# Reciprocal spread of both attention layers: 32-row matmuls over two PSUM banks, with the copy to SBUF in two halves

A Trainium2 kernel in raw Bass, reviewed for correctness before it was run.

## The reference

~~~python
import numpy as np
import jax
import jax.numpy as jnp
def _softmax(x, axis=-1):
    return jax.nn.softmax(x, axis=axis)
def _gelu(x):
    return jax.nn.gelu(x, approximate=True)
def _silu(x):
    return jax.nn.silu(x)
def _sigmoid(x):
    return jax.nn.sigmoid(x)
def _layernorm(x, axis=-1, eps=1e-05):
    m = jnp.mean(x, axis=axis, keepdims=True)
    v = jnp.var(x, axis=axis, keepdims=True)
    return (x - m) / jnp.sqrt(v + eps)
def _scatter_add(tgt, idx, src, axis=0):
    return tgt.at[idx].add(src)
def _segment_sum(src, seg, n):
    return jax.ops.segment_sum(src, seg, n)
kernel_name = 'mk_xattn_ffn_d2_seqx_r8_e0443e'
def setup_inputs(seed: int=0):
    np.random.seed(seed)
    _w = jnp.asarray
    def _rec_inputs():
        import jax
        import jax.numpy as jnp
        _rk = jax.random.key(seed)
        x = -0.0002928 + 1 * jax.random.normal(jax.random.fold_in(_rk, 1), (4, 512, 128), jnp.float32)
        _lenS = 512 - jax.random.randint(jax.random.fold_in(_rk, 7), (4,), 0, max(1, 512 // 4) + 1, jnp.int32)
        _lenS2 = 32 - jax.random.randint(jax.random.fold_in(_rk, 8), (4,), 0, max(1, 32 // 4) + 1, jnp.int32)
        _ctx_1024P = jax.random.normal(jax.random.fold_in(_rk, 11), (4, 16, 128), jnp.float32)
        _ctx_1024c = jax.random.dirichlet(jax.random.fold_in(_rk, 511), 0.3 * jnp.ones((16,), jnp.float32), (4, 32))
        _ctx_1024t = jnp.einsum('bsk,bkd->bsd', _ctx_1024c, _ctx_1024P)
        _ctx_1024t = _ctx_1024t * jax.lax.rsqrt(jnp.mean(jnp.square(_ctx_1024t)) + 1e-12) * 0.953939
        ctx_1024 = -1.39393e-06 + 0.999914 * (_ctx_1024t + 0.3 * jax.random.normal(jax.random.fold_in(_rk, 611), (4, 32, 128), jnp.float32))
        return (x, ctx_1024)
    x, ctx_1024 = _rec_inputs()
    def _L0_xattn_setup():
        import jax, jax.numpy as jnp
        import numpy as np
        B, SQ, SKV, D, H = (2, 256, 256, 128, 16)
        HD = D // H
        ROPE_BASE = 10000.0
        def _rope_interleaved(x):
            s, hd = (x.shape[1], x.shape[-1])
            dim = hd // 2
            freqs = jnp.exp(-jnp.arange(dim, dtype=x.dtype) * jnp.log(jnp.asarray(ROPE_BASE, x.dtype)) / dim)
            ang = jnp.arange(s, dtype=x.dtype)[:, None] * freqs[None, :]
            cos = jnp.cos(ang)[None, :, None, :]
            sin = jnp.sin(ang)[None, :, None, :]
            xe, xo = (x[..., ::2], x[..., 1::2])
            re = xe * cos - xo * sin
            ro = xe * sin + xo * cos
            return jnp.stack([re, ro], axis=-1).reshape(x.shape)
        key = jax.random.key(seed)
        ks = jax.random.split(key, 6)
        s = 1.0 / np.sqrt(D)
        return {'x_q': jax.random.normal(ks[0], (B, SQ, D), jnp.float32), 'x_kv': jax.random.normal(ks[1], (B, SKV, D), jnp.float32), 'wq': jax.random.normal(ks[2], (D, D), jnp.float32) * s, 'bq': jnp.zeros((D,), jnp.float32), 'wk': jax.random.normal(ks[3], (D, D), jnp.float32) * s, 'bk': jnp.zeros((D,), jnp.float32), 'wv': jax.random.normal(ks[4], (D, D), jnp.float32) * s, 'bv': jnp.zeros((D,), jnp.float32), 'wo': jax.random.normal(ks[5], (D, D), jnp.float32) * s, 'bo': jnp.zeros((D,), jnp.float32)}
    _L0_xattn_all = _L0_xattn_setup()
    _L0_xattn_in = {k: v for k, v in _L0_xattn_all.items() if k in ('wq', 'bq', 'wk', 'bk', 'wv', 'bv', 'wo', 'bo')}
    del _L0_xattn_all
    def _L0_ffn_setup():
        import jax, jax.numpy as jnp
        import numpy as np
        B, S, H = (4, 256, 128)
        E = 8
        GS = 2
        NG = E // GS
        F = int(H * 4 * (2.0 / 3.0))
        key = jax.random.key(seed)
        ks = jax.random.split(key, 7)
        sc_h = 1.0 / np.sqrt(H)
        sc_f = 1.0 / np.sqrt(F)
        return {'x': jax.random.normal(ks[0], (B, S, H), dtype=jnp.float32), 'Wr': jax.random.normal(ks[1], (H, E), dtype=jnp.float32) * sc_h, 'br': jnp.zeros((E,), dtype=jnp.float32), 'W_up': jax.random.normal(ks[2], (NG, H, F), dtype=jnp.float32) * sc_h, 'b_up': jax.random.normal(ks[3], (NG, F), dtype=jnp.float32) * 0.01, 'W_down': jax.random.normal(ks[4], (E, F, H), dtype=jnp.float32) * sc_f, 'b_down': jax.random.normal(ks[5], (E, H), dtype=jnp.float32) * 0.01}
    _L0_ffn_all = _L0_ffn_setup()
    _L0_ffn_in = {k: v for k, v in _L0_ffn_all.items() if k in ('Wr', 'br', 'W_up', 'b_up', 'W_down', 'b_down')}
    del _L0_ffn_all
    def _L1_xattn_setup():
        import jax, jax.numpy as jnp
        import numpy as np
        DIM = 128
        NHEADS = 8
        HEAD_DIM = DIM // NHEADS
        ROPE_BASE = 10000.0
        def _rope(t, positions):
            d = t.shape[-1]
            inv_freq = 1.0 / ROPE_BASE ** (jnp.arange(0, d, 2, dtype=jnp.float32) / d)
            freqs = positions[:, None].astype(jnp.float32) * inv_freq
            emb = jnp.concatenate([freqs, freqs], axis=-1)
            cos = jnp.cos(emb)[None, :, None, :].astype(t.dtype)
            sin = jnp.sin(emb)[None, :, None, :].astype(t.dtype)
            t1, t2 = jnp.split(t, 2, axis=-1)
            rot = jnp.concatenate([-t2, t1], axis=-1)
            return t * cos + rot * sin
        key = jax.random.key(seed)
        k1, k2, k3, k4, k5 = jax.random.split(key, 5)
        B, T, S = (2, 256, 375)
        w_std = 1.0 / np.sqrt(DIM)
        return {'x': jax.random.normal(k1, (B, T, DIM), dtype=jnp.float32), 'xmel': jax.random.normal(k2, (B, S, DIM), dtype=jnp.float32), 'Wq': jax.random.normal(k3, (DIM, DIM), dtype=jnp.float32) * w_std, 'Wkv': jax.random.normal(k4, (2 * DIM, DIM), dtype=jnp.float32) * w_std, 'Wout': jax.random.normal(k5, (DIM, DIM), dtype=jnp.float32) * w_std}
    _L1_xattn_all = _L1_xattn_setup()
    _L1_xattn_in = {k: v for k, v in _L1_xattn_all.items() if k in ('Wq', 'Wkv', 'Wout')}
    del _L1_xattn_all
    def _L1_ffn_setup():
        import jax, jax.numpy as jnp
        import numpy as np
        NUM_GEMMS = 8
        HIDDEN = 128
        INTER = 512
        key = jax.random.key(seed)
        k_x, k_w1, k_b1, k_w2, k_b2 = jax.random.split(key, 5)
        x = jax.random.normal(k_x, (8, 256, HIDDEN), dtype=jnp.float32)
        s1 = 1.0 / np.sqrt(HIDDEN)
        s2 = 1.0 / np.sqrt(INTER)
        W1 = jax.random.uniform(k_w1, (NUM_GEMMS, INTER, HIDDEN), jnp.float32, -s1, s1)
        b1 = jax.random.uniform(k_b1, (NUM_GEMMS, INTER), jnp.float32, -s1, s1)
        W2 = jax.random.uniform(k_w2, (NUM_GEMMS, HIDDEN, INTER), jnp.float32, -s2, s2)
        b2 = jax.random.uniform(k_b2, (NUM_GEMMS, HIDDEN), jnp.float32, -s2, s2)
        return {'x': x, 'W1': W1, 'b1': b1, 'W2': W2, 'b2': b2}
    _L1_ffn_all = _L1_ffn_setup()
    _L1_ffn_in = {k: v for k, v in _L1_ffn_all.items() if k in ('W1', 'b1', 'W2', 'b2')}
    del _L1_ffn_all
    return {'x': x, 'ctx_1024': ctx_1024, 'L0_xattn_wq': _L0_xattn_in['wq'], 'L0_xattn_bq': _L0_xattn_in['bq'], 'L0_xattn_wk': _L0_xattn_in['wk'], 'L0_xattn_bk': _L0_xattn_in['bk'], 'L0_xattn_wv': _L0_xattn_in['wv'], 'L0_xattn_bv': _L0_xattn_in['bv'], 'L0_xattn_wo': _L0_xattn_in['wo'], 'L0_xattn_bo': _L0_xattn_in['bo'], 'L0_ffn_Wr': _L0_ffn_in['Wr'], 'L0_ffn_br': _L0_ffn_in['br'], 'L0_ffn_W_up': _L0_ffn_in['W_up'], 'L0_ffn_b_up': _L0_ffn_in['b_up'], 'L0_ffn_W_down': _L0_ffn_in['W_down'], 'L0_ffn_b_down': _L0_ffn_in['b_down'], 'L1_xattn_Wq': _L1_xattn_in['Wq'], 'L1_xattn_Wkv': _L1_xattn_in['Wkv'], 'L1_xattn_Wout': _L1_xattn_in['Wout'], 'L1_ffn_W1': _L1_ffn_in['W1'], 'L1_ffn_b1': _L1_ffn_in['b1'], 'L1_ffn_W2': _L1_ffn_in['W2'], 'L1_ffn_b2': _L1_ffn_in['b2']}
def reference(x, ctx_1024, L0_xattn_wq, L0_xattn_bq, L0_xattn_wk, L0_xattn_bk, L0_xattn_wv, L0_xattn_bv, L0_xattn_wo, L0_xattn_bo, L0_ffn_Wr, L0_ffn_br, L0_ffn_W_up, L0_ffn_b_up, L0_ffn_W_down, L0_ffn_b_down, L1_xattn_Wq, L1_xattn_Wkv, L1_xattn_Wout, L1_ffn_W1, L1_ffn_b1, L1_ffn_W2, L1_ffn_b2):
    import jax
    import jax.numpy as jnp
    def _L0_xattn_ref(x_q, x_kv, wq, bq, wk, bk, wv, bv, wo, bo):
        import jax, jax.numpy as jnp
        import numpy as np
        B, SQ, SKV, D, H = (2, 256, 256, 128, 16)
        HD = D // H
        ROPE_BASE = 10000.0
        def _rope_interleaved(x):
            s, hd = (x.shape[1], x.shape[-1])
            dim = hd // 2
            freqs = jnp.exp(-jnp.arange(dim, dtype=x.dtype) * jnp.log(jnp.asarray(ROPE_BASE, x.dtype)) / dim)
            ang = jnp.arange(s, dtype=x.dtype)[:, None] * freqs[None, :]
            cos = jnp.cos(ang)[None, :, None, :]
            sin = jnp.sin(ang)[None, :, None, :]
            xe, xo = (x[..., ::2], x[..., 1::2])
            re = xe * cos - xo * sin
            ro = xe * sin + xo * cos
            return jnp.stack([re, ro], axis=-1).reshape(x.shape)
        b, sq, _ = x_q.shape
        skv = x_kv.shape[1]
        q = (jnp.einsum('bsd,ed->bse', x_q, wq) + bq).reshape(b, sq, H, HD)
        k = (jnp.einsum('bsd,ed->bse', x_kv, wk) + bk).reshape(b, skv, H, HD)
        v = (jnp.einsum('bsd,ed->bse', x_kv, wv) + bv).reshape(b, skv, H, HD)
        q = _rope_interleaved(q)
        k = _rope_interleaved(k)
        scores = jnp.einsum('bqhd,bkhd->bhqk', q, k) / jnp.sqrt(jnp.asarray(HD, q.dtype))
        attn = jax.nn.softmax(scores, axis=-1)
        ctx = jnp.einsum('bhqk,bkhd->bqhd', attn, v).reshape(b, sq, D)
        return jnp.einsum('bsd,ed->bse', ctx, wo) + bo
    def _L0_ffn_ref(x, Wr, br, W_up, b_up, W_down, b_down):
        import jax, jax.numpy as jnp
        import numpy as np
        B, S, H = (4, 256, 128)
        E = 8
        GS = 2
        NG = E // GS
        F = int(H * 4 * (2.0 / 3.0))
        b, s, h = x.shape
        n_tok = b * s
        k = n_tok // E
        xf = x.reshape(n_tok, h)
        logits = xf @ Wr + br
        Sm = jax.nn.softmax(logits, axis=-1)
        G_t, idx_t = jax.lax.top_k(Sm.T, k)
        G = G_t.T
        idx = idx_t.T
        tokens = xf[idx]
        group = jnp.arange(E) // GS
        Wu = W_up[group]
        bu = b_up[group]
        mid = jax.nn.silu(jnp.einsum('keh,ehf->kef', tokens, Wu) + bu)
        out = jnp.einsum('kef,efh->keh', mid, W_down) + b_down
        y = jnp.zeros_like(xf).at[idx].add(G[..., None] * out)
        return y.reshape(b, s, h)
    def _L1_xattn_ref(x, xmel, Wq, Wkv, Wout):
        import jax, jax.numpy as jnp
        import numpy as np
        DIM = 128
        NHEADS = 8
        HEAD_DIM = DIM // NHEADS
        ROPE_BASE = 10000.0
        def _rope(t, positions):
            d = t.shape[-1]
            inv_freq = 1.0 / ROPE_BASE ** (jnp.arange(0, d, 2, dtype=jnp.float32) / d)
            freqs = positions[:, None].astype(jnp.float32) * inv_freq
            emb = jnp.concatenate([freqs, freqs], axis=-1)
            cos = jnp.cos(emb)[None, :, None, :].astype(t.dtype)
            sin = jnp.sin(emb)[None, :, None, :].astype(t.dtype)
            t1, t2 = jnp.split(t, 2, axis=-1)
            rot = jnp.concatenate([-t2, t1], axis=-1)
            return t * cos + rot * sin
        B, T, C = x.shape
        S = xmel.shape[1]
        H, D = (NHEADS, C // NHEADS)
        q = (x @ Wq.T).reshape(B, T, H, D)
        kv = (xmel @ Wkv.T).reshape(B, S, 2, H, D)
        q = _rope(q, jnp.arange(T))
        k = _rope(kv[:, :, 0], jnp.arange(S))
        v = kv[:, :, 1]
        scale = (C // H) ** (-0.25)
        q = q * scale
        k = k * scale
        scores = jnp.einsum('bthd,bshd->bhts', q, k)
        attn = jax.nn.softmax(scores, axis=-1)
        out = jnp.einsum('bhts,bshd->bthd', attn, v)
        out = out.reshape(B, T, C)
        return out @ Wout.T
    def _L1_ffn_ref(x, W1, b1, W2, b2):
        import jax, jax.numpy as jnp
        import numpy as np
        NUM_GEMMS = 8
        HIDDEN = 128
        INTER = 512
        orig_shape = x.shape
        token_num = int(np.prod(orig_shape[:-1]))
        m = token_num // NUM_GEMMS
        xg = x.reshape(NUM_GEMMS, m, HIDDEN)
        h1 = jnp.einsum('gmh,goh->gmo', xg, W1) + b1[:, None, :]
        h2 = jnp.einsum('gmo,gho->gmh', h1, W2) + b2[:, None, :]
        return h2.reshape(orig_shape)
    x = x + _L0_xattn_ref(_layernorm(x, axis=-1), ctx_1024, L0_xattn_wq, L0_xattn_bq, L0_xattn_wk, L0_xattn_bk, L0_xattn_wv, L0_xattn_bv, L0_xattn_wo, L0_xattn_bo)
    x = x + _L0_ffn_ref(_layernorm(x, axis=-1), L0_ffn_Wr, L0_ffn_br, L0_ffn_W_up, L0_ffn_b_up, L0_ffn_W_down, L0_ffn_b_down)
    x = x + _L1_xattn_ref(_layernorm(x, axis=-1), ctx_1024, L1_xattn_Wq, L1_xattn_Wkv, L1_xattn_Wout)
    x = x + _L1_ffn_ref(_layernorm(x, axis=-1), L1_ffn_W1, L1_ffn_b1, L1_ffn_W2, L1_ffn_b2)
    return x
_drawn_inputs = setup_inputs
def setup_inputs(seed=0):
    import zlib
    import numpy as np
    out = dict(_drawn_inputs(seed))
    spreads = {'L0_xattn_bq': (0.0, 0.1),
     'L0_xattn_bk': (0.0, 0.444),
     'L0_xattn_bv': (0.0, 0.1),
     'L0_xattn_bo': (0.0, 0.1),
     'L0_ffn_br': (0.0, 0.1)}
    factors = {'L0_ffn_b_up': 31.069, 'L0_ffn_b_down': 8.0, 'L1_ffn_b1': 2.723, 'L1_ffn_b2': 3.125}
    for name, (base, spread) in spreads.items():
        noise = np.random.default_rng([zlib.crc32(name.encode()), seed]).standard_normal(out[name].shape)
        drawn = base * np.exp(spread * noise) if base else spread * noise
        out[name] = jnp.asarray(drawn.astype(out[name].dtype))
    for name, factor in factors.items():
        out[name] = (out[name] * factor).astype(out[name].dtype)
    return out
~~~

## The kernel before

This version passed the check below.

Parts that the change does not touch are left out, as marked.

~~~python
from contextlib import ExitStack
import numpy as np
import concourse.bass as bass
from concourse import mybir
B, SEQ, D = 4, 512, 128
KV = 32
P = 128
N_TOK = B * SEQ
TILES = N_TOK // P
TPB = SEQ // P
HEADS = (16, 8)
EXPERTS, GROUPS = 8, 4
CAP = N_TOK // EXPERTS
HALVES = CAP // P
F = int(D * 4 * (2.0 / 3.0))
FT = (F + P - 1) // P
BIAS_ROW = 96
F_LAST = BIAS_ROW
GEMMS, INTER = 8, 512
OT = INTER // P
TPG = TILES // GEMMS
BITS = 3
STEPS = 10
UPPER_STEPS = 4
FIRST_WIDE = 10
CANDS = (1 << BITS) - 1
ROW = D + EXPERTS
SLOT_B = 16
EPS = 1e-5
WARM0, WARM2 = (6, 4), 10
KEEP, KEEP_SLOTS, KEEP_ROWS = 6, 18, 12
KEEP_RAMP = 8, 8
WHILE_LN = 5
Y_BUFFERS = 4
RSQRT_AT = 3
LN_EXP = "natural_log_exp_and_others"
# ... lines 37 to 39 left out
ALU = mybir.AluOpType
ACT = mybir.ActivationFunctionType
X_AXIS = mybir.AxisListType.X
def columns(**widths):
    at, out = 0, {}
    for name, width in widths.items():
        out[name] = (at, at + width)
        at += width
    return out, at
C32, C32_W = columns(ident=P, head0=16, head1=8, four0=4, four1=4, bv=P, ones=P, vmask0=P, vmask1=P, expert=P, crow=8)
CSUM, CSUM_W = columns(sum0=P, sum1=2 * 32, spread0=4 * P, spread1=4 * P)
CSM, CSM_W = columns(tri=P, ones=P, neg0=4 * P, neg1=2 * P)
C16, C16_W = columns(iota=P, token=TILES * P, place=8 * P)
FIRST_W = C32["vmask0"][0]
W_Q, W_QS, W_K, W_KS, W_V, W_O = range(6)
# ... lines 55 to 62 left out
def build(nc, ins, out):
    with ExitStack() as ctx:
        def sb(name, shape, dt=F32):
            return ctx.enter_context(nc.sbuf_tensor(name, shape, dt))
        def sem(name):
            return ctx.enter_context(nc.semaphore(name))
        bank = [ctx.enter_context(nc.psum_tensor(f"bank{i}", [P, 512], F32)) for i in range(8)]
        TX = bank[0]
        ring = bank[1:4]
        score_bank = bank[4:6]
        ctx_bank, sum_bank = bank[6], bank[7]
        q1_bank = ctx_bank, sum_bank
        last_ctx, last_sum = ring[0], ring[1]
        w21_bank = TX, ring[2]
        fin_bank = ring[2], ctx_bank, score_bank[0], ring[0]
        dispatch = nc.dram_tensor("dispatch_rows", [N_TOK, ROW], F32).ap()
        y = [nc.dram_tensor(f"y{i}", [N_TOK, D], F32).ap() for i in range(Y_BUFFERS)]
# ... lines 80 to 85 left out
        def k32(name):
            return c32[:, C32[name][0]:C32[name][1]]
        def ksm(name):
            return csm[:, CSM[name][0]:CSM[name][1]]
        def ksum(name):
            return csum[:, CSUM[name][0]:CSUM[name][1]]
        def k16(name):
            return c16[:, C16[name][0]:C16[name][1]]
        w_att = [sb(f"w_att{a}", [P, 6, D]) for a in range(2)]
        b_col = sb("b_col", [P, 4])
# ... lines 96 to 137 left out
        probs = [probs_all[:, i, :] for i in range(4)]
        recip = sb("recip", [P, SEQ])
        recip_few = sb("recip_few", [P, P])
        att_t = [sb(f"att_t{i}", [P, SEQ]) for i in range(2)]
        logit_t = sb("logit_t", [P, SEQ])
# ... lines 143 to 190 left out
        class Attention:
            def __init__(self, a):
                self.a, self.heads = a, HEADS[a]
                self.hg = self.heads // 4
                self.cols = 4 * D // self.heads
                self.k_bank = score_bank[1 - a]
                self.v_bank = (TX, ring[2])[a]
                self.scale = float(D // self.heads) ** -0.5
                if a == 0:
# ... lines 200 to 220 left out
                self.recip_ready = sem(f"recip_ready_{a}")
                self.spread_psum = sem(f"spread_psum_{a}")
                self.spread_ready = sem(f"spread_ready_{a}")
                self.att_ready = sem(f"att_ready_{a}")
                self.out_psum = sem(f"out_psum_{a}")
# ... lines 226 to 253 left out
        def counted_parts(s):
            cut = TILES // 2 if s < UPPER_STEPS else FIRST_WIDE
            return slice(0, cut), slice(cut, TILES)
        def tok(ap):
            return ap.rearrange("(p t) d -> p t d", t=TILES)
        def wait_tokens_early(engine, n, b, j=TPB - 1):
            on_dve = 1 + n // 2
# ... lines 261 to 271 left out
        def _(sp):
            def get(dst, src, name):
                sp.dma_start(dst, src).then_inc(load[name], 16)
            def get_x(b):
                get(x_in[:, TPB * b:TPB * (b + 1), :], ins["x"][:, TPB * b:TPB * (b + 1), :], f"x{b}")
# ... lines 277 to 301 left out
            for b in range(B):
                span = slice(TPB * b, TPB * (b + 1))
                wait_tokens_late(sp, 1, b)
                sp.dma_start(tok(dispatch)[:, span, 0:D], xn[:, span, :]).then_inc(dispatched[0], 16)
# ... lines 306 to 312 left out
            for b in range(B):
                span = slice(TPB * b, TPB * (b + 1))
                sp.dma_start(y_back[i][:, span, :], tok(y[i])[:, span, :]).then_inc(y_loaded[b], 16)
            for b in range(B):
# ... lines 317 to 322 left out
        def pe_transpose_context(pe, L):
            pe.wait_ge(load["ctx"], 16)
            pe.wait_ge(load["c32_first"], 16)
            nc.tensor.transpose(score_bank[0][:, 0:P], ctx_rows[:, :], k32("ident")).then_inc(L.ctx_psum, 1)
        def pe_project_keys(pe, L):
            W = w_att[L.a]
            pe.wait_ge(load[f"w_att{L.a}"], 16)
            pe.wait_ge(att[0].ctx_t_ready, 1)
            keys = ctx_t[:, :, 0, :]
            nc.tensor.matmul(L.k_bank[:, 0:P], W[:, W_K, :], keys, start=True, stop=True)
            nc.tensor.matmul(L.k_bank[:, P:2 * P], W[:, W_KS, :], keys, start=True, stop=True).then_inc(L.k_psum, 1)
        def pe_project_values(pe, L):
            for b in range(B):
                last = nc.tensor.matmul(L.v_bank[:, b * P:(b + 1) * P], ctx_t[:, b, :, :], w_att[L.a][:, W_V, :],
                                        start=True, stop=L.a == 1)
                if L.a == 0:
                    last = nc.tensor.matmul(L.v_bank[:, b * P:(b + 1) * P], k32("ones"), k32("bv"),
                                            start=False, stop=True)
            last.then_inc(L.v_psum, 1)
        def dve_rotate_keys(dve, chain, L):
# ... lines 343 to 366 left out
        def four_heads(engine, L):
            o = k_bd[:, :, :].rearrange("p b (h k) -> p b h k", h=4)
            return engine.tensor_tensor(o, k_rot[:, :, None, :].to_broadcast([P, B, 4, KV]),
                                        k32(f"four{L.a}")[:, None, :, None].to_broadcast([P, B, 4, KV]), ALU.mult)
        def spread_keys(engine, L, b):
            o = k_bdr[:, b, 0:L.heads * KV].rearrange("p (h k) -> p h k", h=L.heads)
            return engine.tensor_tensor(o, k_rot[:, b:b + 1, :].to_broadcast([P, L.heads, KV]),
                                        k32(f"head{L.a}")[:, :, None].to_broadcast([P, L.heads, KV]), ALU.mult)
        def pe_transpose_tokens(pe, n, b, dst):
            for j in range(TPB):
                (wait_tokens_late if n % 2 else wait_tokens_early)(pe, n, b, j)
                last = nc.tensor.transpose(dst[:, j * P:(j + 1) * P], xn[:, TPB * b + j, :], k32("ident"))
            last.then_inc(xn_psum[n], 1)
        def use_max(L, b):
            return 2 if b == 0 else (2 + L.hg) * b
        def use_q(L, b):
            return 0 if b == 0 else (2 + L.hg) * (b - 1) + L.hg
        def ring_uses(L):
            return use_max(L, B - 1) + L.hg
        def pe_fill(pe, L, u):
            if u >= 3:
                pe.wait_ge(L.ring_read, u - 2)
            return ring[u % 3]
        def pe_project_q(pe, L, n, b):
            pe.wait_ge(xn_t_ready[n], b + 1)
            for i in range(2):
                q_product(L, b, i, pe_fill(pe, L, use_q(L, b) + i)).then_inc(L.ring_filled, 1)
        def q_product(L, b, i, dst):
            rhs = xn_t[:, TPB * b:TPB * (b + 1), :].rearrange("p j t -> p (j t)")
            return nc.tensor.matmul(dst[:, :], w_att[L.a][:, (W_Q, W_QS)[i], :], rhs, start=True, stop=True)
        def pe_project_q1(pe, L, n, i):
            pe.wait_ge(xn_t_ready[n], 2)
            q_product(L, 1, i, q1_bank[i]).then_inc(L.q1_psum, 1)
        def pe_max_scores(pe, L, b, i):
            width = L.heads * KV
            per = 512 // width
            dst = pe_fill(pe, L, use_max(L, b) + i)
            pe.wait_ge(L.qr_ready, b + 1)
            for k in range(per):
                j = i * per + k
                last = nc.tensor.matmul(dst[:, k * width:(k + 1) * width], q_tr[b % 2][:, j * P:(j + 1) * P],
                                        k_bdr[:, b, 0:width], start=True, stop=True)
            last.then_inc(L.ring_filled, 1)
        def pe_transpose_maxima(pe, L, n, b):
            rows_m = 2 * L.heads
            if b == B - 1:
                pe.wait_ge(xn_t_ready[n + 1], 1)
            pe.wait_ge(L.m_ready, b + 1)
            mt = TX[:, :].bitcast(BF16)
            for j in range(TPB):
                last = nc.tensor.transpose(mt[0:rows_m, j * P:(j + 1) * P], m_hl[b % 2][:, j, 0:rows_m], ident_bf[:, :])
            last.then_inc(L.m_psum, 1)
        def pe_scores(pe, L, b, g):
            v = L.hg * b + g
            if g == 0:
                pe.wait_ge(L.q_ready, b + 1)
                if L.a == 0 and b == 0:
                    pe.wait_ge(L.k_bd_pool, 1)
            if v >= 2:
                pe.wait_ge(L.probs_ready, v - 1)
            rows_g = slice(g * L.cols, (g + 1) * L.cols)
            nc.tensor.matmul(score_bank[v % 2][:, :], k_bd[rows_g, b, :], q_t[b % 2][rows_g, :],
                             start=True, stop=False)
        def pe_subtract_maxima(pe, L, b, g):
            if g == 0:
                pe.wait_ge(L.m_t_ready, b + 1)
            nc.tensor.matmul(score_bank[(L.hg * b + g) % 2][:, :], ksm(f"neg{L.a}")[:, g * P:(g + 1) * P], m_t[b % 2][:, :],
                             start=False, stop=True).then_inc(L.scores_ready, 1)
        def pe_spread(pe, L, b):
            dst = last_sum if b == B - 1 else sum_bank
            pe.wait_ge(L.recip_ready, b + 1)
            for c in range(4):
                last = nc.tensor.matmul(dst[:, c * P:(c + 1) * P], ksum(f"spread{L.a}")[:, c * P:(c + 1) * P],
                                        recip_few[:, :], start=True, stop=True)
            last.then_inc(L.spread_psum, 1)
        def act_spread(act, L, b):
            act.wait_ge(L.spread_psum, b + 1)
            if b >= 1:
                act.wait_ge(L.att_ready, b)
            nc.scalar.activation(recip[:, :], (last_sum if b == B - 1 else sum_bank)[:, :],
                                 ACT.Copy).then_inc(L.spread_ready, 1)
        def pe_values(pe, L, b):
            last_batch = b == B - 1
            if last_batch:
                pe.wait_ge(L.ring_read, ring_uses(L))
            for summing in (False, True):
                if summing:
                    dst = last_sum if last_batch else sum_bank
                    if 1 <= b < B - 1:
                        pe.wait_ge(L.resid_done, b)
                else:
                    dst = last_ctx if last_batch else ctx_bank
                    if 1 <= b < B - 1:
                        pe.wait_ge(L.att_ready, b)
                if summing:
                    pe.wait_ge(load["csum"], 16)
                    for g in range(L.hg):
                        for c in range(4):
                            last = nc.tensor.matmul(dst[32 * c:32 * c + 32, 0:P], ksum(f"sum{L.a}")[:, 32 * g:32 * g + 32],
                                                    probs[(L.hg * b + g) % 4][:, c * P:(c + 1) * P],
                                                    start=(g == 0), stop=(g == L.hg - 1), skip_group_check=True)
                    last.then_inc(L.sum_ready, 1)
                    continue
                for g in range(L.hg):
                    pe.wait_ge(L.probs_ready, L.hg * b + g + 1)
                    last = nc.tensor.matmul(dst[g * L.cols:(g + 1) * L.cols, :], v_bd[:, b, g * L.cols:(g + 1) * L.cols],
                                            probs[(L.hg * b + g) % 4][:, :], start=True, stop=True)
                last.then_inc(L.ctx_ready, 1)
        def pe_project_out(pe, L, b):
            pe.wait_ge(L.att_ready, b + 1)
            if b == B - 1:
                pe.wait_ge(L.resid_done, b)
            for j in range(TPB):
                last = nc.tensor.matmul(sum_bank[:, j * P:(j + 1) * P], att_t[b % 2][:, j * P:(j + 1) * P],
                                        w_att[L.a][:, W_O, :], start=True, stop=True)
            last.then_inc(L.out_psum, 1)
        def keep_clock(n, dst):
            for _ in range(n):
                nc.tensor.matmul(dst[:, :], ksm("ones"), ksm("neg0"), start=True, stop=True)
        def pe_attention(pe, L, n, aside):
            def keys_ready(b):
                if L.a == 0 and b == 0:
                    pe.wait_ge(L.k_bd_dve, 1)
                else:
                    pe.wait_ge(L.k_bd_pool, b + 1 if L.a == 0 else b + 2)
            pe_transpose_tokens(pe, n, 0, TX)
            if L.a == 0:
                pe_project_keys(pe, L)
# ... lines 495 to 497 left out
            if L.a == 1:
                pe_transpose_tokens(pe, n, 1, sum_bank)
                keep_clock(KEEP_RAMP[0], TX)
            keys_ready(0)
            for i in range(L.hg):
                pe_max_scores(pe, L, 0, i)
            for g in range(2):
                pe_scores(pe, L, 0, g)
            if L.a == 0:
                pe_transpose_tokens(pe, n, 1, sum_bank)
            pe.wait_ge(load["csm"], 16)
            pe.wait_ge(ident_ready, 1)
            pe.wait_ge(L.v_bd_ready, 1)
            for b in range(B):
                pe_transpose_maxima(pe, L, n, b)
                if b == 0:
                    pe_project_q1(pe, L, n, 0)
                    for g in range(2):
                        pe_subtract_maxima(pe, L, 0, g)
                    pe_project_q1(pe, L, n, 1)
                    for g in range(2, L.hg):
                        pe_scores(pe, L, 0, g)
                    for g in range(2, L.hg):
                        pe_subtract_maxima(pe, L, 0, g)
                    if L.a == 1:
                        keep_clock(KEEP_RAMP[1], TX)
                    pe_transpose_tokens(pe, n, 2, TX)
                    keys_ready(1)
                    for g in range(L.hg):
                        pe_max_scores(pe, L, 1, g)
                else:
                    if b + 1 < B:
                        keys_ready(b + 1)
                    for pair in range(0, L.hg, 2):
                        for g in (pair, pair + 1):
                            pe_scores(pe, L, b, g)
                        for g in (pair, pair + 1):
                            pe_subtract_maxima(pe, L, b, g)
                        if pair == 0:
                            pe_spread(pe, L, b - 1)
                        if b + 1 < B:
                            for g in (pair, pair + 1):
                                pe_max_scores(pe, L, b + 1, g)
                if b == B - 1:
                    break
                if b == 1:
                    pe_transpose_tokens(pe, n, 3, TX)
                if b >= 1:
                    pe_project_out(pe, L, b - 1)
                if b + 2 < B:
                    pe_project_q(pe, L, n, b + 2)
                else:
                    pe_transpose_tokens(pe, n + 1, b - 2, TX)
                if b == 0:
                    pe.wait_ge(L.q_ready, 2)
                pe_values(pe, L, b)
            pe_values(pe, L, B - 1)
            if L.a == 0:
                pe_project_keys(pe, att[1])
            pe_project_out(pe, L, B - 2)
            pe_spread(pe, L, B - 1)
            pe_transpose_tokens(pe, n + 1, 1, TX)
            aside()
            pe_project_out(pe, L, B - 1)
        def act_tokens(act, n, b, src):
            act.wait_ge(xn_psum[n], b + 1)
            nc.scalar.activation(xn_t[:, TPB * b:TPB * (b + 1), :].rearrange("p j t -> p (j t)"), src[:, :],
                                 ACT.Copy).then_inc(xn_t_ready[n], 1)
        def act_attention(act, L, n):
            def tokens(b):
                act_tokens(act, n, b, sum_bank if b == 1 else TX)
            def rounded_q(b):
                act.wait_ge(L.q_ready, b + 1)
                nc.scalar.activation(q_tr[b % 2][:, :], q_t[b % 2][:, :], ACT.Copy).then_inc(L.qr_ready, 1)
            if L.a == 1:
                tokens(0)
                act_rough(act, n, 1)
            if L.a == 0:
                rounded_q(0)
                tokens(1)
            else:
                tokens(1)
                rounded_q(0)
                act_rough(act, n, 2)
            for b in range(B):
                rows_m = 2 * L.heads
                act.wait_ge(L.m_psum, b + 1)
                nc.scalar.activation(m_t[b % 2][0:rows_m, :], TX[:, :].bitcast(BF16)[0:rows_m, 0:SEQ],
                                     ACT.Copy).then_inc(L.m_t_ready, 1)
                if L.a == 0 and b == 0:
                    act_rough(act, n, 2)
                if 1 <= b < B - 1:
                    rounded_q(b + 1)
                for g in range(L.hg):
                    v = L.hg * b + g
                    act.wait_ge(L.scores_ready, v + 1)
                    if v >= 4:
                        act.wait_ge(L.sum_ready, (v - 4) // L.hg + 1)
                    nc.scalar.activation(probs[v % 4][:, :], score_bank[v % 2][:, :], ACT.Exp,
                                         scale=L.scale).then_inc(L.probs_ready, 1)
                    if v == 1:
# ... lines 599 to 605 left out
                elif b == B - 2:
                    act_tokens(act, n + 1, 0, TX)
                if 1 <= b < B - 1:
                    act_rough(act, n + 1, b - 1)
            act_spread(act, L, B - 1)
            act_tokens(act, n + 1, 1, TX)
            act_rough(act, n + 1, B - 2)
        def dve_attention(dve, chain, L, n, resid, early):
            cos, sin = rope[L.a][:, 0, :], rope[L.a][:, 1, :]
            def query(b):
                if b >= 1:
                    dve.wait_ge(L.q_ready, b)
                u = use_q(L, b)
                for i, (dst, table) in enumerate(((q_a, cos), (q_b, sin))):
                    if b == 1:
                        src, filled, read, count = q1_bank[i], L.q1_psum, L.q1_read, i + 1
                    else:
                        src, filled, read, count = ring[(u + i) % 3], L.ring_filled, L.ring_read, u + i + 1
                    dve.wait_ge(filled, count)
                    if L.a == 0:
                        nc.vector.scalar_tensor_tensor(dst[:, :], src[:, :], b_col[:, i:i + 1], table,
                                                       ALU.add, ALU.mult).then_inc(read, 1)
                    else:
                        nc.vector.tensor_tensor(dst[:, :], src[:, :], table, ALU.mult).then_inc(read, 1)
                dve.wait_ge(read, count)
                nc.vector.tensor_tensor(q_t[b % 2][:, :], q_a[:, :], q_b[:, :], ALU.add).then_inc(L.q_ready, 1)
            def maximum(b):
                per = TPB // L.hg
                for i in range(L.hg):
                    if i == L.hg // 2 and b >= 2:
                        scale(b - 2)
                    u = use_max(L, b) + i
                    dve.wait_ge(L.ring_filled, u + 1)
                    nc.vector.tensor_reduce(m_max[:, i * per:(i + 1) * per, 0:L.heads],
                                            ring[u % 3][:, :].rearrange("p (j h k) -> p j h k", j=per, h=L.heads),
                                            X_AXIS, ALU.max).then_inc(L.ring_read, 1)
                dve.wait_ge(L.ring_read, use_max(L, b) + L.hg)
                hi, lo = m_hl[b % 2][:, :, 0:L.heads], m_hl[b % 2][:, :, L.heads:2 * L.heads]
                chain.step(nc.vector.tensor_copy(hi, m_max[:, :, 0:L.heads]))
                chain.settle()
                nc.vector.tensor_tensor(lo, m_max[:, :, 0:L.heads], hi, ALU.subtract).then_inc(L.m_ready, 1)
            def invert(b):
                dve.wait_ge(L.sum_ready, b + 1)
                nc.vector.reciprocal(recip_few[:, :], (last_sum if b == B - 1 else sum_bank)[:, 0:P]).then_inc(L.recip_ready, 1)
            def scale(b):
                dve.wait_ge(L.spread_ready, b + 1)
                nc.vector.tensor_tensor(att_t[b % 2][:, :], (last_ctx if b == B - 1 else ctx_bank)[:, :], recip[:, :],
                                        ALU.mult).then_inc(L.att_ready, 1)
            def residual(b):
                dve.wait_ge(L.out_psum, b + 1)
                if L.a == 0:
                    dve.wait_ge(bo_added, b + 1)
                span = slice(TPB * b, TPB * (b + 1))
                nc.vector.tensor_tensor(x_mid[:, span, :].rearrange("p j d -> p (j d)"), sum_bank[:, :],
                                        resid[:, span, :].rearrange("p j d -> p (j d)"),
                                        ALU.add).then_inc(L.resid_done, 1)
                dve.wait_ge(L.resid_done, b + 1)
                dve_moments(chain, n + 1, x_mid, b)
            early(0)
            query(0)
            early(1)
            maximum(0)
            early(2)
            query(1)
            early(3)
            for b in range(B):
                if b + 1 < B:
                    maximum(b + 1)
                else:
                    scale(b - 1)
                if 1 <= b < B - 1:
                    residual(b - 1)
                if b + 2 < B:
                    query(b + 2)
                invert(b)
            if L.a == 0:
                dve.wait_ge(L.k_bd_pool, B)
                dve_rotate_keys(dve, chain, att[1])
            residual(B - 2)
            scale(B - 1)
            residual(B - 1)
        def dve_moments(chain, n, x, b):
            for t in range(TPB * b, TPB * (b + 1)):
                chain.step(nc.vector.bn_stats(stats[:, t, :], x[:, t, :]))
            chain.settle()
            for t in range(TPB * b, TPB * (b + 1)):
                last = nc.vector.bn_aggr(moments[:, t, :], stats[:, t, :])
            last.then_inc(moments_ready[n], 1)
        def rough_count(n, b):
            return B * n + b + 1
        def act_rough(act, n, b):
            span = slice(TPB * b, TPB * (b + 1))
            act.wait_ge(moments_ready[n], b + 1)
            nc.scalar.activation(ln_s[:, span], moments[:, span, 1], ACT.Ln, bias=eps[:, 0:1]).then_inc(log_ready, 1)
            act.wait_ge(log_ready, rough_count(n, b))
            nc.scalar.activation(rstd[:, span], ln_s[:, span], ACT.Exp, scale=-0.5).then_inc(rough_ready, 1)
        def dve_refine(dve, chain, n, b, batches=1):
            span = slice(TPB * b, TPB * (b + batches))
            r, a, v = rstd[:, span], ln_a[:, span], ln_v[:, span]
            dve.wait_ge(moments_ready[n], b + batches)
# ... lines 706 to 716 left out
        def pool_refine(pool, chain, n, b):
            ops = nc.gpsimd
            span = slice(TPB * b, TPB * (b + 1))
            r, a, v = rstd[:, span], ln_a[:, span], ln_v[:, span]
            pool.wait_ge(moments_ready[n], b + 1)
# ... lines 722 to 731 left out
        def pool_centre(x, span):
            return nc.gpsimd.tensor_tensor(xn[:, span, :], x[:, span, :],
                                           moments[:, span, 0:1].to_broadcast([P, TPB, D]), ALU.subtract)
        def pool_normalise(pool, chain, x, n, b):
            pool_refine(pool, chain, n, b)
            if n == 1 or n == 3:
                pool.wait_ge(xn_psum[n - 1], b + 1)
            span = slice(TPB * b, TPB * (b + 1))
            chain.step(pool_centre(x, span))
            chain.settle()
# ... lines 742 to 744 left out
        def _(pool):
            chain = Chain(pool, pool_step)
            P_ = nc.gpsimd
# ... lines 748 to 803 left out
            AHEAD = 6
# ... lines 805 to 811 left out
            for b in range(2, B):
                span = slice(TPB * b, TPB * (b + 1))
                pool.wait_ge(y_loaded[b], 16)
                P_.tensor_tensor(x_in[:, span, :], x_in[:, span, :], x_add[:, span, :], ALU.add).then_inc(sum_pool, 1)
# ... lines 816 to 822 left out
            def final(b):
                span = slice(TPB * b, TPB * (b + 1))
                pool.wait_ge(fin_copied, b + 1)
                pool.wait_ge(x3c_ready, b + 1)
# ... lines 827 to 832 left out
            pool.wait_ge(xn_psum[2], B - 1)
            pool_centre(x_mid, slice(TPB * (B - 2), TPB * (B - 1))).then_inc(xn_pool[3], 1)
            add_bias(B - 2)
            final(0)
# ... lines 837 to 840 left out
        def _(act):
            def get(dst, src, name):
                act.dma_start(dst, src).then_inc(load[name], 16)
            probes = [0]
            def load_table(function):
# ... lines 846 to 855 left out
            nc.scalar.activation(
                ctx_t[:, :, :, :],
                score_bank[0][:, 0:P].rearrange("p (b k) -> p b k", b=B)[:, :, None, :].to_broadcast([P, B, 4, KV]),
                ACT.Copy).then_inc(att[0].ctx_t_ready, 1)
            act_tokens(act, 0, 0, TX)
            act_rough(act, 0, 1)
            nc.scalar.activation(ident_bf[:, :], k32("ident"), ACT.Copy).then_inc(ident_ready, 1)
            act_attention(act, att[0], 0)
            def combined(g):
                act.wait_ge(w21_psum, g + 1)
                nc.scalar.activation(w21[:, g, :], w21_bank[g % 2][:, 0:D], ACT.Copy).then_inc(w21_ready, 1)
            for g in range(WHILE_LN):
                if g == RSQRT_AT:
# ... lines 869 to 878 left out
            for g in range(GEMMS):
                half = g // 4
                nc.scalar.activation(c_one[:, g, :], bank[7][:, half * D:(half + 1) * D], ACT.Copy,
                                     scale=k32("crow")[:, g:g + 1]).then_inc(c_one_ready, 1)
            for g in range(WHILE_LN, GEMMS):
                combined(g)
            load_table(ACT.Silu)
            def copy_rows(e):
                act.wait_ge(rows_psum, e + 1)
                if e >= 2:
                    act.wait_ge(up_psum, e - 1)
                nc.scalar.activation(rows_t[e % 2][:, :], bank[e % 2][:, 0:CAP], ACT.Copy).then_inc(rows_t_ready, 1)
            copy_rows(0)
            for e in range(EXPERTS):
# ... lines 893 to 905 left out
            for b in range(2):
                act.wait_ge(fin_psum, b + 1)
                nc.scalar.activation(xn[:, TPB * b:TPB * (b + 1), :].rearrange("p j d -> p (j d)"), fin_bank[b][:, :],
                                     ACT.Copy).then_inc(fin_copied, 1)
            for b, src in ((B - 2, TX), (B - 1, score_bank[1])):
                act_tokens(act, 3, b, src)
                if b == B - 2:
                    act_rough(act, 3, B - 1)
        @block.vector
        def _(dve):
            chain = Chain(dve, dve_step)
            V = nc.vector
# ... lines 918 to 953 left out
            chain.step(V.tensor_copy(weight_hi[:, :, :], weight[:, :, :].bitcast(BF16)[:, :, 1:2 * EXPERTS:2]))
            def bias_sum(half):
                dve.wait_ge(load["b2b"], 16)
                dve.wait_ge(cb_psum, half + 1)
                V.tensor_tensor(c21[:, 4 * half:4 * half + 4, :].rearrange("p g d -> p (g d)"), bank[half][:, :],
                                b2b[:, 4 * half:4 * half + 4, :].rearrange("p g d -> p (g d)"),
                                ALU.add).then_inc(c21_ready, 1)
            between = {1: lambda: dve_values(dve, att[1]),
# ... lines 962 to 1021 left out
            for h in range(2):
                for i, dst in enumerate((onehot_a, onehot_b)):
                    sp_ = slice(8 * h, 8 * h + 8)
                    ins_ = V.tensor_tensor(dst[:, sp_, :, :],
                                           pos_h[:, i, sp_, :][:, :, None, :].to_broadcast([P, 8, 16, EXPERTS]),
                                           digits[:, sp_, :, :], ALU.is_equal)
# ... lines 1028 to 1045 left out
            def sum_up(b):
                span = slice(TPB * b, TPB * (b + 1))
                dve.wait_ge(y_loaded[b], 16)
                V.tensor_tensor(x_in[:, span, :], x_in[:, span, :], x_add[:, span, :], ALU.add).then_inc(x2_ready, 1)
# ... lines 1050 to 1070 left out
            for b in (B - 2, B - 1):
                dve.wait_ge(x3c_ready, b + 1)
                dve.wait_ge(fin_psum, b + 1)
                for j in range(TPB):
                    t = TPB * b + j
                    if b == B - 1 and j == TPB // 2:
                        dve.wait_ge(fin_psum, B + 1)
                    src = last_sum if b == B - 1 and j >= TPB // 2 else fin_bank[b]
                    V.scalar_tensor_tensor(xn[:, t, :], src[:, j * D:(j + 1) * D], rstd[:, t:t + 1],
                                           x_add[:, t, :], ALU.mult, ALU.add).then_inc(fin_ready, 1)
        @block.tensor
        def _(pe):
            def raise_clock(n):
                for _ in range(n):
                    nc.tensor.matmul(TX[:, 0:P], zero[:, :], zero[:, :], start=True, stop=True)
            pe.wait_ge(zeroed, 1)
            raise_clock(WARM0[0])
# ... lines 1088 to 1102 left out
            def route(b):
                pe.wait_ge(xn_t_ready[1], b + 1)
                return nc.tensor.matmul(bank[4][32 * b:32 * b + 32, :], wr[:, :],
                                        xn_t[:, TPB * b:TPB * (b + 1), :].rearrange("p j t -> p (j t)"),
                                        start=True, stop=True)
            pe.wait_ge(load["router"], 32)
            pe_transpose_tokens(pe, 1, B - 2, ring[1])
# ... lines 1110 to 1119 left out
            pe_project_values(pe, att[1])
            def bias_rows(half):
                for k in range(OT):
                    for q in range(4):
                        g = 4 * half + q
                        last = nc.tensor.matmul(bank[7][32 * q:32 * q + 32, half * D:(half + 1) * D], b1c[:, k, :],
                                                w2t[:, g, k, :], start=(k == 0), stop=(k == OT - 1),
                                                skip_group_check=True)
                last.then_inc(c_psum, 1)
            def bias_everywhere(half):
                pe.wait_ge(w21_ready, GEMMS)
                pe.wait_ge(c_one_ready, 4 * (half + 1))
                nc.tensor.matmul(bank[half][:, :], k32("ones"),
                                 c_one[:, 4 * half:4 * half + 4, :].rearrange("p g d -> p (g d)"),
                                 start=True, stop=True).then_inc(cb_psum, 1)
            for s in range(STEPS):
                for t in range(TILES):
# ... lines 1137 to 1151 left out
            pre = bank[5][:, 0:2 * (TILES + 1) * EXPERTS].rearrange("p (k t e) -> p k t e", k=2, t=TILES + 1)
            nc.tensor.matmul(pre, ksm("tri"), picks[:, :, :, :], start=True, stop=True)
            for t in range(TILES):
                last = nc.tensor.matmul(pre[:, :, t + 1:TILES + 1, :], ksm("ones"),
                                        picks[:, :, t:t + 1, :].to_broadcast([P, 2, TILES - t, EXPERTS]),
                                        start=False, stop=True, skip_group_check=True)
            last.then_inc(prefix_ready, 1)
            keep_clock(KEEP_SLOTS, bank[0])
# ... lines 1160 to 1247 left out
def _constants():
# ... lines 1249 to 1251 left out
    c32 = np.zeros((P, C32_W), np.float32)
    def put(dst, table, name, value):
        dst[:, table[name][0]:table[name][1]] = value
    put(c32, C32, "ident", np.eye(P))
# ... lines 1256 to 1288 left out
def kernel(**inputs):
# ... lines 1290 to 1305 left out
    arrays = {
# ... lines 1307 to 1314 left out
        "br": np.tile(np.pad(g["L0_ffn_br"], (0, 32 - EXPERTS)), B).reshape(P, 1),
# ... lines 1316 to 1326 left out
    for name, a in arrays.items():
        a = np.ascontiguousarray(a)
        feed[f"in_{name}"] = a
        ins[name] = nc.dram_tensor(f"in_{name}", a.shape, mybir.dt.from_np(a.dtype), kind="ExternalInput").ap()
    out = nc.dram_tensor("out", (P, TILES, D), F32, kind="ExternalOutput").ap()
# ... lines 1332 to 1335 left out
~~~

## The change

The spread expands the per-head reciprocal sums to all context rows. For token chunk c only rows 32c to 32c+31 of `recip_few` matter, so each product now contracts over those 32 rows, letting products on different row groups of the PE array overlap. Chunks 0 and 1 go to one bank and chunks 2 and 3 to another, issued alternately. ScalarE copies each half as soon as its bank is complete, and the semaphore targets double to match.

~~~diff
--- before.py
+++ after.py
@@ -432,20 +432,26 @@
                 pe.wait_ge(L.m_t_ready, b + 1)
             nc.tensor.matmul(score_bank[(L.hg * b + g) % 2][:, :], ksm(f"neg{L.a}")[:, g * P:(g + 1) * P], m_t[b % 2][:, :],
                              start=False, stop=True).then_inc(L.scores_ready, 1)
         def pe_spread(pe, L, b):
-            dst = last_sum if b == B - 1 else sum_bank
             pe.wait_ge(L.recip_ready, b + 1)
-            for c in range(4):
-                last = nc.tensor.matmul(dst[:, c * P:(c + 1) * P], ksum(f"spread{L.a}")[:, c * P:(c + 1) * P],
-                                        recip_few[:, :], start=True, stop=True)
-            last.then_inc(L.spread_psum, 1)
+            for c in (0, 2, 1, 3):
+                rows_c = slice(32 * c, 32 * c + 32)
+                last = nc.tensor.matmul(spread_banks(b)[c // 2][:, c * P:(c + 1) * P],
+                                        ksum(f"spread{L.a}")[rows_c, c * P:(c + 1) * P],
+                                        recip_few[rows_c, :], start=True, stop=True)
+                if c % 2:
+                    last.then_inc(L.spread_psum, 1)
+        def spread_banks(b):
+            return (last_sum, score_bank[1]) if b == B - 1 else (sum_bank, TX)
         def act_spread(act, L, b):
-            act.wait_ge(L.spread_psum, b + 1)
             if b >= 1:
                 act.wait_ge(L.att_ready, b)
-            nc.scalar.activation(recip[:, :], (last_sum if b == B - 1 else sum_bank)[:, :],
-                                 ACT.Copy).then_inc(L.spread_ready, 1)
+            for half in range(2):
+                act.wait_ge(L.spread_psum, 2 * b + half + 1)
+                cols = slice(2 * P * half, 2 * P * (half + 1))
+                nc.scalar.activation(recip[:, cols], spread_banks(b)[half][:, cols],
+                                     ACT.Copy).then_inc(L.spread_ready, 1)
         def pe_values(pe, L, b):
             last_batch = b == B - 1
             if last_batch:
                 pe.wait_ge(L.ring_read, ring_uses(L))
@@ -540,8 +546,9 @@
                                 pe_max_scores(pe, L, b + 1, g)
                 if b == B - 1:
                     break
                 if b == 1:
+                    pe.wait_ge(L.spread_ready, 2)
                     pe_transpose_tokens(pe, n, 3, TX)
                 if b >= 1:
                     pe_project_out(pe, L, b - 1)
                 if b + 2 < B:
@@ -647,9 +654,9 @@
             def invert(b):
                 dve.wait_ge(L.sum_ready, b + 1)
                 nc.vector.reciprocal(recip_few[:, :], (last_sum if b == B - 1 else sum_bank)[:, 0:P]).then_inc(L.recip_ready, 1)
             def scale(b):
-                dve.wait_ge(L.spread_ready, b + 1)
+                dve.wait_ge(L.spread_ready, 2 * (b + 1))
                 nc.vector.tensor_tensor(att_t[b % 2][:, :], (last_ctx if b == B - 1 else ctx_bank)[:, :], recip[:, :],
                                         ALU.mult).then_inc(L.att_ready, 1)
             def residual(b):
                 dve.wait_ge(L.out_psum, b + 1)
~~~

## The check

The check is the build for the chip, then a run in the instruction-level simulator with its race detector on. The run must end, and the outputs must be finite and agree with the reference within bounds. The ways it can end:

A. it passes
B. a data race: two accesses to the same memory (SBUF, PSUM or DRAM) that nothing orders, a PSUM bank conflict among them
C. a semaphore race: a wait that different increments can meet, or an increment or clear that is not ordered with a wait and can change what the wait sees
D. deadlock or hang: instructions wait on each other for ever, whether the build finds the cycle, the simulator stops, or the run times out
E. NaN or inf turns up in an output or on the way
F. wrong values: finite, but they differ from the reference by more than the check allows
G. a read of memory that was never written or still holds another tile's data, or an access out of bounds
H. the build refuses the kernel: no space, an operand or instruction that the hardware rules do not allow, or a check of the builder such as low-precision accumulation
I. the chip stops the program with an error

## The review, before the run

**Semaphore counts.** The order `(0, 2, 1, 3)` increments `spread_psum` at c=1 and c=3. By then the first bank holds columns 0:256, and then the second holds 256:512. `act_spread` waits for `2 * b + half + 1` and reads exactly those columns. `spread_ready` rises by two per batch, and `scale` waits for `2 * (b + 1)`. Each semaphore has one incrementing engine, in order.

**TX, batches 0 to 2.** `pe_spread(b-1)` follows `pe_subtract_maxima` with g=0. That call waits for `m_t_ready`, so ScalarE has already read the maxima out of TX. The next PE writes to TX are these:
- b=1: token transpose 3, guarded by the new `pe.wait_ge(L.spread_ready, 2)`.
- b=2: transpose of `n + 1`, batch 0. It comes after `pe_project_out(1)`, which waits for `att_ready` 2 and so for `spread_ready` 4.
- b=3: transpose of `n + 1`, batch 1. It comes after `pe_project_out(2)`, hence after `spread_ready` 6.

**score_bank[1], last batch.** Its last score is v=15 (layer 0) or v=7 (layer 1). `pe_values(B - 1)` waits for `probs_ready` 16 or 8, so the Exp has read the bank. `pe_project_keys(att[1])` writes `score_bank[0]`, a different bank. `pe_project_out(B - 1)` waits for `att_ready` 4, so later PE writes to bank 5 follow ScalarE's read. The one gap is `aside()`, whose body is not shown and which runs between the spread and that wait.

**sum_bank and last_sum.** `recip_ready` shows that `invert` has read columns 0:128. The next PE write to `sum_bank` follows `att_ready`. While ScalarE reads the first half, only c=3 can still be writing, and it is in the other bank.

**SBUF reuse.** `recip` is protected by `att_ready >= b`, now taken before both halves. `recip_few` is rewritten only after the next `sum_ready`, which PE raises after the spread.

**Deadlock.** The new PE wait needs ScalarE to reach `act_spread(0)` before it blocks on token batch 3. The lines that place it are left out. At b=2, however, `act_spread(1)` must already precede `act_tokens(n + 1, 0)` in the same branch chain, so a uniform placement puts it first at b=1 too. All scores for b=1 are issued before the new wait.

**Operands and values.** K=32 at start partition 96 is already used by `k_bd[rows_g, b, :]` in layer 0. Both operands use the same `rows_c`. The sums for chunk c are written at `dst[32 * c:32 * c + 32, 0:P]`, so the dropped rows of spread block c must have been zeros. Each product is its own start/stop group with disjoint columns, so clearing the written bits loses nothing.

**Least trusted place.** c=0 (row tile 0) and c=1 (row tile 32) write the same bank and all quadrants, with only c=2 (row tile 64) between them; c=2 and c=3 do the same in the second bank. The Trainium skill's "TensorE: Matmul & The Clock Gate" says disjoint row tiles start about 4 ns apart. Its "PSUM — Partial Sum Buffer" says two row tiles of one tiling mode writing one bank and quadrant collide.

At 128 columns, even one pass at 2.4 GHz lasts about 53 ns, so c=1 can start while c=0 is still writing. Alternating banks separates neighbours, not chunks two apart. Four row tiles would need four banks, or a wait between the pairs.

The older code gives no precedent: `pe_scores` puts neighbouring row groups in different score banks, and full-array products and `probs_ready` waits come before a bank is reused. So on silicon this is a genuine hazard. Whether the check sees it depends on the detector modelling row-tile overlap within the PE. If it takes PE writes in program order, nothing is reported and the values are right. The remaining semaphore chains all close, so passing is slightly more likely.

Chances: A 0.52, B 0.32, C 0.02, D 0.05, E 0.01, F 0.03, G 0.01, H 0.03, I 0.01.

Forecast: A.

## The result

The version failed with a data race.

~~~text
PsumBankConflict: PSUM bank conflict (core 0): PE WRITE(bank7) and the earlier PE WRITE(bank7) both use PSUM bank 7, partitions 0-31, and nothing orders them: the earlier instruction is PE instruction #88 and engine PE is only synchronized with PE instructions through #83. PSUM collision: two Tensor Engine matmuls from different row tiles (stationary operands at SBUF partitions 0 and 32, tiling mode 32x128) write the same PSUM bank quadrant (partitions 0-127 and 0-127) without ordering. The PE array runs different row tiles of one tiling mode concurrently; on trn2 this is NRT error 1004 (PSUM_COLLISION) at 4 or more fp32 columns per matmul and silently wrong sums at 1-2 columns. Order the two with a semaphore wait, or put them on different banks. (neuron-cc's scheduler fences such pairs, in a pass concourse does not run; Tile serializes the accesses to each PSUM bank.)
Prior Instruction I-1540 :  PE Matmult wait:S[recip_ready_0]>=1 out=[dt.float32@bank7_set:[[512, 128], [1, 128]]] in=[dt.float32@recip_few_set:[[128, 32], [1, 128]], dt.float32@csum_set+192:[[1216, 32], [1, 128]]] start_tensor_calc=True stop_tensor_calc=True tile_size=(32, 128) tile_position=(0, 0) 
Current Instruction I-1542 :  PE Matmult out=[dt.float32@bank7_set+128:[[512, 128], [1, 128]]] in=[dt.float32@recip_few_set+4096:[[128, 32], [1, 128]], dt.float32@csum_set+39232:[[1216, 32], [1, 128]]] start_tensor_calc=True stop_tensor_calc=True tile_size=(32, 128) tile_position=(32, 0)  update:S[spread_psum_0]++1
~~~

## The repair

A later version passed the same check. Against the failing version:

~~~diff
--- before.py
+++ after.py
@@ -429,19 +429,19 @@
                              start=True, stop=False)
         def pe_subtract_maxima(pe, L, b, g):
             if g == 0:
                 pe.wait_ge(L.m_t_ready, b + 1)
             nc.tensor.matmul(score_bank[(L.hg * b + g) % 2][:, :], ksm(f"neg{L.a}")[:, g * P:(g + 1) * P], m_t[b % 2][:, :],
                              start=False, stop=True).then_inc(L.scores_ready, 1)
         def pe_spread(pe, L, b):
             pe.wait_ge(L.recip_ready, b + 1)
             for c in (0, 2, 1, 3):
-                rows_c = slice(32 * c, 32 * c + 32)
+                rows_c = slice(2 * KV * (c // 2), 2 * KV * (c // 2 + 1))
                 last = nc.tensor.matmul(spread_banks(b)[c // 2][:, c * P:(c + 1) * P],
                                         ksum(f"spread{L.a}")[rows_c, c * P:(c + 1) * P],
                                         recip_few[rows_c, :], start=True, stop=True)
                 if c % 2:
                     last.then_inc(L.spread_psum, 1)
         def spread_banks(b):
             return (last_sum, score_bank[1]) if b == B - 1 else (sum_bank, TX)
         def act_spread(act, L, b):
             if b >= 1:
~~~

## Why

**The fault.** `rows_c = slice(32 * c, 32 * c + 32)` gives each of the four spread products its own 32-partition contraction. Their stationary operands start at partitions 0, 32, 64 and 96, so they are four row tiles in 32x128 mode. `spread_banks(b)[c // 2]` supplies only two banks. So c=0 and c=1 share one bank and c=2 and c=3 share the other. Each product writes all 128 output partitions, so each pair meets in every quadrant. Disjoint columns do not help, because the conflict is judged by bank and quadrant.

**Reading the message.** The wait `recip_ready_0>=1` is `pe.wait_ge(L.recip_ready, b + 1)` for layer 0 with b=0. In this layout `spread0` begins at column 128 + 64 = 192, and a row is 1216 wide.
- I-1540 reads `csum_set+192` and `recip_few_set` from row 0, and writes bank 7 from column 0. That is c=0.
- I-1542 reads `csum_set+39232` = 32·1216 + 192 + 128 and `recip_few_set+4096` = 32·128, and writes `bank7_set+128`. That is c=1. Its update of `spread_psum_0` matches `if c % 2`.

In the order `(0, 2, 1, 3)` only c=2 lies between them. It goes to `TX` and carries no wait or increment. The tool says PE is synchronized only through #83, while c=0 is #88. Nothing therefore holds c=1 until c=0 has finished writing bank 7, and the two run on tile positions (0, 0) and (32, 0). Alternating the banks separates neighbours in the order, but not products two apart.

The earlier version wrote all four products into one bank with the full 128 partitions. That is a single row tile, and it passed.

**The repair.** One line changes:

`rows_c = slice(2 * KV * (c // 2), 2 * KV * (c // 2 + 1))`

With `KV = 32` this is rows 0 to 63 for c=0 and c=1, and rows 64 to 127 for c=2 and c=3. The row tile now follows the bank: both products in a bank use the same row tile, and products in different row tiles use different banks. This cures the fault and does not merely silence the check, because no two row tiles of one spread write the same bank any more. Overlap between the two halves of the array remains possible.

Each product now also contracts the 32 rows of its neighbour chunk. These must meet zeros in the spread table. The table's construction is not printed, but the full-row version and the repaired version both passed, so the extra rows do no harm to the values.

**What is not to blame.** The two-bank split, the order `(0, 2, 1, 3)`, the half copies in `act_spread`, the doubled counts and `pe.wait_ge(L.spread_ready, 2)` all stand in the passing version. The bank split is even needed by the repair, since its two row tiles must not share a bank.

**What is not settled.** The run stopped at the first pair. By the code the same clash recurs for c=2 with c=3, for the later batches and for layer 1, but no run shows those. The message's other cure, a semaphore wait between the pair, is not run.

## On a chip

Yes, it would do harm on a chip. The Trainium skill ("PSUM — Partial Sum Buffer") and the tool message agree that two row tiles of one tiling mode writing one bank and quadrant raise PSUM_COLLISION (error 1004) on trn2 at 4 or more fp32 columns, and these products write 128. This program itself was not run on a chip.

## The review in hindsight

The review named the cause exactly: "c=0 (row tile 0) and c=1 (row tile 32) write the same bank and all quadrants, with only c=2 (row tile 64) between them". It also saw that "Alternating banks separates neighbours, not chunks two apart", and it called this a genuine hazard on silicon. It then chose A, with 0.32 for B.

The step that went wrong is the weighing that followed "If it takes PE writes in program order, nothing is reported". It gave better than even odds, without support, to a race detector that does not model overlap inside the PE. The check's own list puts "a PSUM bank conflict among them" under B, and the review had already established a documented conflict with no wait in the code to order it. Its own timing showed the overlap: about 4 ns between starts of disjoint row tiles against about 53 ns for 128 columns. With no line to close that suspicion, the forecast should have followed it.

The runs contradict nothing else in the review. The semaphore counts, the guards on `TX` and the reuse of `score_bank[1]` belong to code that the passing version keeps. Its remark that "Four row tiles would need four banks, or a wait between the pairs" is sound. The repair took a third way, with two row tiles for two banks.

## What to carry to other kernels

When a matmul's contraction is cut to a slice of partitions, write down each product's row tile and PSUM bank side by side. Any two products from different row tiles of one tiling mode that would meet in one bank and quadrant need the same row tile, different banks or quadrants, or a wait or an explicit drain between them that shows the earlier product complete; in this check disjoint columns and a product in between order nothing. Choose the slice so that the row tile is a function of the bank. The check run above does model this overlap inside the PE, so an unordered pair should be expected to fail.
